# A change to a kernel

A Trainium2 kernel in Tile for eight cores. Each change is traced through the code before it is run; then its result is given, and at the end why.

## The inputs

From the reference program:

~~~python
kernel_name = 'mk_decoder_postln_d1_seqx_r8_0d24fe'
~~~

The reference program's inputs, by name, type and shape, before any split over the cores:

~~~text
x: bfloat16 [16, 100, 128]
ctx_1024: bfloat16 [16, 1444, 128]
L0_attn_Wh: bfloat16 [128, 128]
L0_attn_bh: bfloat16 [128]
L0_attn_Wq: bfloat16 [128, 128]
L0_attn_bq: bfloat16 [128]
L0_attn_Wk: bfloat16 [128, 128]
L0_attn_bk: bfloat16 [128]
L0_attn_Wv: bfloat16 [128, 128]
L0_attn_bv: bfloat16 [128]
L0_attn_beta: bfloat16 [128]
L0_attn_ln_w: bfloat16 [128]
L0_attn_ln_b: bfloat16 [128]
L0_attn_Wo: bfloat16 [128, 128]
L0_attn_bo: bfloat16 [128]
L0_xattn_qln_g: bfloat16 [128]
L0_xattn_qln_b: bfloat16 [128]
L0_xattn_kvln_g: bfloat16 [128]
L0_xattn_kvln_b: bfloat16 [128]
L0_xattn_Wq: bfloat16 [128, 128]
L0_xattn_Wk: bfloat16 [128, 128]
L0_xattn_Wv: bfloat16 [128, 128]
L0_xattn_Wg: bfloat16 [128, 128]
L0_xattn_bg: bfloat16 [128]
L0_xattn_Wo: bfloat16 [128, 128]
L0_ffn_Wr: bfloat16 [128, 8]
L0_ffn_Wg: bfloat16 [8, 128, 512]
L0_ffn_Wu: bfloat16 [8, 128, 512]
L0_ffn_Wd: bfloat16 [8, 512, 128]
~~~

## The kernel

This version passes the check below. Lines that stand in the diff are not repeated here, as marked.

~~~python
import math
import numpy as np
import ml_dtypes
import concourse.tile as tile
from concourse import bass, mybir
N_CORES = 8
NB = 2
NQ = 100
C = 128
NH = 16
KEYS = 1444
NT = 11
REM = KEYS - NT * 128
NE = 8
HID = 512
EPS = 1e-5
DEPTH_SCALE = 1.0 / math.sqrt(12)
F32 = mybir.dt.float32
BF16 = mybir.dt.bfloat16
ALU = mybir.AluOpType
# ... lines 21 to 29 stand in the diff
    j = np.arange(128)
# ... lines 31 to 42 stand in the diff
    return {"x": (ax, None, None), "ctx_1024": (ax, None, None)}
def kernel(tc, ins, outs):
    nc = tc.nc
    x, ctx, out = ins["x"], ins["ctx_1024"], outs[0]
    V, S, G, T = nc.vector, nc.scalar, nc.gpsimd, nc.tensor
    consts_d = nc.inline_tensor(_consts())
    from contextlib import ExitStack
# ... lines 50 to 56 stand in the diff
        def col(name):
            return ins[name][:].unsqueeze(1)
        xs = cp.tile([NQ, NB, C], BF16, name="xs")
        nc.sync.dma_start(out=xs[:], in_=x[:, :, :].rearrange("b n c -> n b c"))
        cst = cp.tile([128, C_END], BF16, name="cst")
# ... lines 62 to 110 stand in the diff
        wu = cp.tile([128, NE, HID], BF16, name="wu")
# ... lines 112 to 175 stand in the diff
            V.tensor_mul(at[:].rearrange("p (m h) -> p m h", h=NH),
                         p3[0:NQ, 0:128].rearrange("p (m h) -> p m h", h=NH),
# ... lines 178 to 380 stand in the diff
            cc.remote_dma_broadcast_einops(every[:], mine[:].rearrange("p b c -> p (b c)"), remote_sem=recv,
                                           repeat="R p f -> S p R f")
            cc.wait_inc(recv, 16, acquire=[every[:]])
        nc.sync.dma_start(out=out[:, :, :].rearrange("(r b) n c -> n r b c", b=NB),
                          in_=every[:].rearrange("p r (b c) -> p r b c", b=NB))
~~~

## The check

Each version is built for the chip and then run in the instruction-level simulator with its race detector on. The run must end, and the outputs must be finite and agree with the reference within bounds. A version can fail by a data race, a semaphore race, a deadlock, NaN or inf, wrong values, a read of memory that it has not written, or a refusal by the build. The simulator fills memory that was never written with NaN and refuses most reads of bytes that still belong to an earlier tile. Tile gives a tile its slot at its first write; tiles of one tag take their slots in the order in which the code first writes them, while other ready work may be reordered; a deadlock over slots is found when the kernel is built.

## Change 1, to the kernel above

~~~diff
--- before.py
+++ after.py
@@ -21,9 +21,8 @@
 ACT = mybir.ActivationFunctionType
 C_ID = 0
 C_M144 = 128
-C_SEL = C_M144 + 144
-C_QM = C_SEL + 144
-C_END = C_QM + 4
+C_HM = C_M144 + 144
+C_END = C_HM + 4
 def _consts():
     a = np.zeros((128, C_END), np.float32)
     a[:, C_ID:C_ID + 128] = np.eye(128)
@@ -31,12 +30,7 @@
     a[:, C_M144:C_M144 + 128] = (j[:, None] % NH) == (j[None, :] % NH)
     a[:, C_M144 + 128:C_M144 + 144] = (j[:, None] % NH) == np.arange(NH)[None, :]
     for i in range(4):
-        off = 9 * i if i < 3 else 0
-        for g in range(4):
-            for e in range(9):
-                a[32 * g + off + e, C_SEL + 36 * i + 9 * g + e] = 1.0
-    for i in range(4):
-        a[:, C_QM + i] = ((j % 32) // 8) == i
+        a[:, C_HM + i] = ((j % 32) // 8) == i
     return a.astype(ml_dtypes.bfloat16)
 def input_shard_spec():
     ax = ("core_a", "core_b", "hbm")
@@ -50,7 +44,7 @@
     with ExitStack() as es:
         cp = es.enter_context(tc.sbuf_pool(name="cp", bufs=1))
         wk = es.enter_context(tc.sbuf_pool(name="wk", bufs=2))
-        pp = es.enter_context(tc.sbuf_pool(name="pp", bufs=3))
+        pp = es.enter_context(tc.sbuf_pool(name="pp", bufs=4))
         ps = es.enter_context(tc.psum_pool(name="ps", bufs=2))
         def row(name):
             return ins[name][:].unsqueeze(0)
@@ -62,49 +56,46 @@
         S.dma_start(out=cst[:], in_=consts_d[:])
         ident = cst[:, C_ID:C_ID + 128]
         m144 = cst[:, C_M144:C_M144 + 144]
-        qmask = cst[:, C_QM:C_QM + 4]
+        hmask = cst[:, C_HM:C_HM + 4]
+        brow = cp.tile([1, 7, 128], BF16, name="brow")
+        BK, BQ, BV, BH, BETA, BO, BG = range(7)
+        for i, nm in enumerate(["attn_bk", "attn_bq", "attn_bv", "attn_bh", "attn_beta"]):
+            G.dma_start(out=brow[:, i, :], in_=row("L0_" + nm))
         wkvh = cp.tile([128, 3, 128], BF16, name="wkvh")
-        nc.sync.dma_start(out=wkvh[:, 0, :], in_=ins["L0_attn_Wk"][:, :])
-        S.dma_start(out=wkvh[:, 1, :], in_=ins["L0_attn_Wv"][:, :])
         wq = cp.tile([128, 128], BF16, name="wq")
-        nc.sync.dma_start(out=wq[:], in_=ins["L0_attn_Wq"][:, :])
-        S.dma_start(out=wkvh[:, 2, :], in_=ins["L0_attn_Wh"][:, :])
-        brow = cp.tile([2, 3, 128], BF16, name="brow")
-        G.memset(brow[:], 0.0)
-        bo_row = cp.tile([1, 128], BF16, name="bo_row")
-        bg_row = cp.tile([1, 128], BF16, name="bg_row")
-        bq_col = cp.tile([128, 1], BF16, name="bq_col")
-        G.dma_start(out=brow[0:1, 0, :], in_=row("L0_attn_bk"))
-        G.dma_start(out=brow[0:1, 1, :], in_=row("L0_attn_bv"))
-        G.dma_start(out=brow[0:1, 2, :], in_=row("L0_attn_bh"))
-        G.dma_start(out=brow[1:2, 2, :], in_=row("L0_attn_beta"))
-        G.dma_start(out=bq_col[:], in_=col("L0_attn_bq"))
+        xw = cp.tile([128, 5, 128], BF16, name="xw")
+        XQ, XK, XV, XG, XO = range(5)
         cx = cp.tile([128, 23, C], BF16, name="cx")
-        G.memset(cx[:, 11, :], 0.0)
-        groups = [(0, 4), (4, 4), (8, 3), (11, 1), (12, 4), (16, 4), (20, 3)]
+        wo = cp.tile([128, 128], BF16, name="wo")
+        lnw_b = cp.tile([NQ, 128], BF16, name="lnw_b")
+        lnb_b = cp.tile([NQ, 128], BF16, name="lnb_b")
+        lncol = cp.tile([128, 4], BF16, name="lncol")
         def load_ctx(b, t0, n, eng):
             s0 = 12 * b + t0
             eng.dma_start(out=cx[:, s0:s0 + n, :],
                           in_=ctx[b, 128 * t0:128 * (t0 + n), :].rearrange("(p t) d -> p t d", t=n))
+        V.memset(cx[:, 11, :], 0.0)
+        nc.sync.dma_start(out=wkvh[:, 0, :], in_=ins["L0_attn_Wk"][:, :])
+        nc.sync.dma_start(out=wq[:], in_=ins["L0_attn_Wq"][:, :])
+        nc.sync.dma_start(out=wkvh[:, 1, :], in_=ins["L0_attn_Wv"][:, :])
         load_ctx(0, 0, 4, nc.sync)
-        lnw_b = cp.tile([NQ, 128], BF16, name="lnw_b")
-        lnb_b = cp.tile([NQ, 128], BF16, name="lnb_b")
-        S.dma_start(out=lnw_b[:], in_=ins["L0_attn_ln_w"][:].partition_broadcast(NQ))
-        S.dma_start(out=lnb_b[:], in_=ins["L0_attn_ln_b"][:].partition_broadcast(NQ))
-        wo = cp.tile([128, 128], BF16, name="wo")
-        nc.sync.dma_start(out=wo[:], in_=ins["L0_attn_Wo"][:, :])
-        G.dma_start(out=bo_row[:], in_=row("L0_attn_bo"))
-        wraw = cp.tile([128, 5, 128], BF16, name="wraw")
-        for i, nm in enumerate(["Wq", "Wk", "Wv", "Wg", "Wo"]):
-            nc.sync.dma_start(out=wraw[:, i, :], in_=ins["L0_xattn_" + nm][:, :])
-        lncol = cp.tile([128, 4], BF16, name="lncol")
+        nc.sync.dma_start(out=wkvh[:, 2, :], in_=ins["L0_attn_Wh"][:, :])
+        nc.sync.dma_start(out=lnw_b[:], in_=ins["L0_attn_ln_w"][:].partition_broadcast(NQ))
+        nc.sync.dma_start(out=lnb_b[:], in_=ins["L0_attn_ln_b"][:].partition_broadcast(NQ))
+        nc.sync.dma_start(out=xw[:, XK, :], in_=ins["L0_xattn_Wk"][:, :])
+        nc.sync.dma_start(out=xw[:, XQ, :], in_=ins["L0_xattn_Wq"][:, :])
+        nc.sync.dma_start(out=xw[:, XV, :], in_=ins["L0_xattn_Wv"][:, :])
         for i, nm in enumerate(["kvln_g", "kvln_b", "qln_g", "qln_b"]):
             G.dma_start(out=lncol[:, i:i + 1], in_=col("L0_xattn_" + nm))
+        G.dma_start(out=brow[:, BO, :], in_=row("L0_attn_bo"))
+        G.dma_start(out=brow[:, BG, :], in_=row("L0_xattn_bg"))
+        nc.sync.dma_start(out=wo[:], in_=ins["L0_attn_Wo"][:, :])
         load_ctx(0, 4, 7, nc.sync)
+        nc.sync.dma_start(out=xw[:, XG, :], in_=ins["L0_xattn_Wg"][:, :])
+        nc.sync.dma_start(out=xw[:, XO, :], in_=ins["L0_xattn_Wo"][:, :])
         nc.sync.dma_start(out=cx[0:REM, 11, :], in_=ctx[0, 128 * NT:KEYS, :])
         nc.sync.dma_start(out=cx[64:64 + REM, 11, :], in_=ctx[1, 128 * NT:KEYS, :])
         load_ctx(1, 0, 11, nc.sync)
-        G.dma_start(out=bg_row[:], in_=row("L0_xattn_bg"))
         wr = cp.tile([128, NE], BF16, name="wr")
         nc.sync.dma_start(out=wr[:], in_=ins["L0_ffn_Wr"][:, :])
         wg = cp.tile([128, NE, HID], BF16, name="wg")
@@ -112,64 +103,72 @@
         wd = cp.tile([128, NE, HID], BF16, name="wd")
         for h in range(2):
             e = slice(4 * h, 4 * h + 4)
-            nc.sync.dma_start(out=wg[:, e, :], in_=ins["L0_ffn_Wg"][e, :, :].rearrange("e c h -> c e h"))
-            nc.sync.dma_start(out=wu[:, e, :], in_=ins["L0_ffn_Wu"][e, :, :].rearrange("e c h -> c e h"))
-            nc.sync.dma_start(out=wd[:, e, :], in_=ins["L0_ffn_Wd"][e, :, :].rearrange("e (p t) c -> p e (t c)", t=4))
-        ones2 = cp.tile([2, 128], BF16, name="ones2")
-        G.memset(ones2[:], 1.0)
-        neghalf = cp.tile([128, 8], F32, name="neghalf")
-        G.memset(neghalf[:], -0.5)
-        vext = cp.tile([128, 23, 4, 64], BF16, name="vext")
-        G.memset(vext[:], 0.0)
-        G.memset(vext[:, :, :, 0:36].rearrange("p t j (i e) -> p t j i e", e=9)[:, :, :, :, 8], 1.0)
-        kT = cp.tile([128, 23, 128], BF16, name="kT")
-        def psm():
-            return ps.tile([128, 512], F32, name="mm", tag="mm")
+            nc.sync.dma_start(out=wg[:, e, :], in_=ins["L0_ffn_Wg"][e].rearrange("e c h -> c e h"))
+            nc.sync.dma_start(out=wu[:, e, :], in_=ins["L0_ffn_Wu"][e].rearrange("e c h -> c e h"))
+            nc.sync.dma_start(out=wd[:, e, :].rearrange("p e (t c) -> p e t c", t=4),
+                              in_=ins["L0_ffn_Wd"][e].rearrange("e (p t) c -> p e t c", t=4))
+        ones = cp.tile([1, 2 * NQ], BF16, name="ones")
+        V.memset(ones[:], 1.0)
+        vo = cp.tile([NQ, NB, 144], BF16, name="vo")
+        V.memset(vo[:, :, 128:144], 1.0)
+        tw = cp.tile([1, 2], F32, name="tw")
+        S.activation(tw[:, 0:1], ones[:, 0:1], ACT.Sigmoid)
+        vext = cp.tile([128, 23, NH, 9], BF16, name="vext")
+        G.memset(vext[:, :, :, 8], 1.0)
+        xhT = cp.tile([128, 23, 128], BF16, name="xhT")
+        neghalf = cp.tile([128, 4], F32, name="neghalf")
+        V.memset(neghalf[:], -0.5)
+        def psm(nm="mm", shape=(128, 512), dt=F32):
+            return ps.tile(list(shape), dt, name=nm, tag="mm", bufs=3)
         def pss():
             return ps.tile([128, 2, 512], F32, name="ss", tag="ss")
-        wT = cp.tile([128, 5, 128], BF16, name="wT")
-        def weight_T():
-            pt = ps.tile([128, 5, 128], BF16, name="wTp", tag="mm")
-            for i in range(5):
-                T.transpose(pt[:, i, :], wraw[:, i, :], ident)
-            S.copy(out=wT[:], in_=pt[:])
         def bn(src, nm):
             st = wk.tile([NQ, 6], F32, name="st" + nm)
             mv = wk.tile([NQ, 2], F32, name="mv" + nm)
             V.bn_stats(st[:], src)
             V.bn_aggr(mv[:], st[:])
             return mv
-        def rsqrt(dst, src, n):
-            G.tensor_tensor(out=dst, in0=src, in1=neghalf[0:src.shape[0], 0:n], op=ALU.pow)
+        def rsqrt(dst, var, eps):
+            p, n = var.shape[0], var.shape[1]
+            ve = wk.tile([128, 4], F32, name="ve")
+            G.tensor_scalar_add(ve[0:p, 0:n], var, eps)
+            G.tensor_tensor(out=dst, in0=ve[0:p, 0:n], in1=neghalf[0:p, 0:n], op=ALU.pow)
+        ptx = psm("xTp", (128, NB, NQ), BF16)
+        for b in range(NB):
+            T.transpose(ptx[:, b, :], xs[:, b, :], ident[0:NQ, 0:NQ])
+        xT = cp.tile([128, NB, NQ], BF16, name="xT")
+        V.tensor_copy(xT[:], ptx[:])
+        pkv = pss()
+        pq = psm("pq")
+        for b in range(NB):
+            T.matmul(pkv[0:NQ, b, 0:128], lhsT=ones[:, 0:NQ], rhs=brow[:, BK, :], start=True, stop=False)
+            T.matmul(pkv[0:NQ, b, 0:128], lhsT=xT[:, b, :], rhs=wkvh[:, 0, :], start=False, stop=True)
+        T.matmul(pq[:, 0:200], lhsT=brow[:, BQ, :], rhs=ones[:], start=True, stop=False)
+        T.matmul(pq[:, 0:200], lhsT=wq[:], rhs=xT[:].rearrange("c b q -> c (b q)"), start=False, stop=True)
+        ks = cp.tile([NQ, NB, 128], BF16, name="ks")
+        S.activation(ks[:], pkv[0:NQ, :, 0:128], ACT.Sigmoid)
+        qT = cp.tile([128, NB, NQ], BF16, name="qT")
+        S.activation(qT[:].rearrange("c b q -> c (b q)"), pq[:, 0:200], ACT.Sigmoid)
+        S.activation(tw[:, 1:2], ks[0:1, 0, 0:1], ACT.Exp)
+        pvh = pss()
+        for b in range(NB):
+            T.matmul(pvh[0:NQ, b, 0:128], lhsT=ones[:, 0:NQ], rhs=brow[:, BV, :], start=True, stop=False)
+            T.matmul(pvh[0:NQ, b, 0:128], lhsT=xT[:, b, :], rhs=wkvh[:, 1, :], start=False, stop=True)
+        V.tensor_copy(vo[:, :, 0:128], pvh[0:NQ, :, 0:128])
+        for b in range(NB):
+            T.matmul(pvh[0:NQ, b, 128:256], lhsT=ones[:, 0:NQ], rhs=brow[:, BH, :], start=True, stop=False)
+            T.matmul(pvh[0:NQ, b, 128:256], lhsT=ones[:, 0:NQ], rhs=brow[:, BETA, :], start=False, stop=False)
+            T.matmul(pvh[0:NQ, b, 128:256], lhsT=xT[:, b, :], rhs=wkvh[:, 2, :], start=False, stop=True)
+        hw = cp.tile([NQ, NB, 128], F32, name="hw")
+        hb = cp.tile([NQ, NB, 128], F32, name="hb")
         def phase_a(b):
             xb = xs[:, b, :]
-            pt = ps.tile([128, NQ], BF16, name="xTp", tag="mm")
-            T.transpose(pt[:], xb, ident[0:NQ, 0:NQ])
-            xT = wk.tile([128, NQ], BF16, name="xT")
-            V.tensor_copy(xT[:], pt[:])
-            pa = pss()
-            kvh = pa[0:NQ, 0, 0:384]
-            T.matmul(kvh, lhsT=xT[:], rhs=wkvh[:].rearrange("c a j -> c (a j)"), start=True, stop=False)
-            T.matmul(kvh, lhsT=ones2[:, 0:NQ], rhs=brow[:].rearrange("c a j -> c (a j)"), start=False, stop=True)
-            qp = pa[:, 1, 0:NQ]
-            T.matmul(qp, lhsT=wq[:], rhs=xT[:], start=True, stop=True)
-            ks = wk.tile([NQ, 128], BF16, name="ks")
-            S.activation(ks[:], pa[0:NQ, 0, 0:128], ACT.Sigmoid)
-            qT = wk.tile([128, NQ], BF16, name="qTa")
-            S.activation(qT[:], qp, ACT.Sigmoid, bias=bq_col[:])
-            vo = wk.tile([NQ, 144], BF16, name="vo")
-            G.memset(vo[:, 128:144], 1.0)
-            V.tensor_copy(vo[:, 0:128], pa[0:NQ, 0, 128:256])
-            hw = wk.tile([NQ, 128], F32, name="hw")
-            V.tensor_mul(hw[:], pa[0:NQ, 0, 256:384], lnw_b[:])
-            hb = wk.tile([NQ, 128], F32, name="hb")
-            V.tensor_mul(hb[:], pa[0:NQ, 0, 256:384], lnb_b[:])
             p2 = psm()
-            T.matmul(p2[:, 0:144], lhsT=ks[:], rhs=vo[:], start=True, stop=True)
+            T.matmul(p2[:, 0:144], lhsT=ks[:, b, :], rhs=vo[:, b, :], start=True, stop=True)
             M = wk.tile([128, 144], BF16, name="M")
             V.tensor_mul(M[:], p2[:, 0:144], m144)
             p3 = psm()
-            T.matmul(p3[0:NQ, 0:144], lhsT=qT[:], rhs=M[:], start=True, stop=True)
+            T.matmul(p3[0:NQ, 0:144], lhsT=qT[:, b, :], rhs=M[:], start=True, stop=True)
             r = wk.tile([NQ, 16], F32, name="rden")
             V.reciprocal(r[:], p3[0:NQ, 128:144])
             at = wk.tile([NQ, 128], F32, name="at")
@@ -178,203 +177,271 @@
                          r[:].unsqueeze(1).to_broadcast([NQ, 8, NH]))
             mv = bn(at[:], "a")
             rs = wk.tile([NQ, 1], F32, name="rsa")
-            ve = wk.tile([NQ, 1], F32, name="vea")
-            V.tensor_scalar_add(ve[:], mv[:, 1:2], EPS)
-            rsqrt(rs[:], ve[:], 1)
-            V.scalar_tensor_tensor(at[:], in0=at[:], scalar=mv[:, 0:1], in1=hw[:], op0=ALU.subtract, op1=ALU.mult)
+            rsqrt(rs[:], mv[:, 1:2], EPS)
+            V.scalar_tensor_tensor(at[:], in0=at[:], scalar=mv[:, 0:1], in1=hw[:, b, :],
+                                   op0=ALU.subtract, op1=ALU.mult)
             gt = wk.tile([NQ, 128], BF16, name="gt")
-            V.scalar_tensor_tensor(gt[:], in0=at[:], scalar=rs[:], in1=hb[:], op0=ALU.mult, op1=ALU.add)
-            pg = ps.tile([128, NQ], BF16, name="gTp", tag="mm")
+            V.scalar_tensor_tensor(gt[:], in0=at[:], scalar=rs[:], in1=hb[:, b, :], op0=ALU.mult, op1=ALU.add)
+            pg = psm("gTp", (128, NQ), BF16)
             T.transpose(pg[:], gt[:], ident[0:NQ, 0:NQ])
             gT = wk.tile([128, NQ], BF16, name="gT")
             V.tensor_copy(gT[:], pg[:])
             p4 = psm()
-            T.matmul(p4[0:NQ, 0:128], lhsT=gT[:], rhs=wo[:], start=True, stop=False)
-            T.matmul(p4[0:NQ, 0:128], lhsT=ones2[0:1, 0:NQ], rhs=bo_row[:], start=False, stop=True)
+            T.matmul(p4[0:NQ, 0:128], lhsT=ones[:, 0:NQ], rhs=brow[:, BO, :], start=True, stop=False)
+            T.matmul(p4[0:NQ, 0:128], lhsT=gT[:], rhs=wo[:], start=False, stop=True)
             y = wk.tile([NQ, 128], F32, name="ya")
             V.scalar_tensor_tensor(y[:], in0=p4[0:NQ, 0:128], scalar=0.0, in1=xb, op0=ALU.max, op1=ALU.add)
             mv = bn(y[:], "b")
-            v2 = wk.tile([NQ, 2], F32, name="v2")
-            V.tensor_scalar(v2[:, 0:1], mv[:, 1:2], 1.0 + EPS, EPS * EPS, op0=ALU.mult, op1=ALU.add)
-            V.tensor_scalar_add(v2[:, 1:2], mv[:, 1:2], EPS)
             r2 = wk.tile([NQ, 2], F32, name="r2")
-            rsqrt(r2[:], v2[:], 2)
+            rsqrt(r2[:, 0:1], mv[:, 1:2], EPS * EPS / (1.0 + EPS))
+            rsqrt(r2[:, 1:2], mv[:, 1:2], EPS)
             z = wk.tile([NQ, 128], BF16, name="z")
             V.tensor_scalar(z[:], y[:], mv[:, 0:1], r2[:, 0:1], op0=ALU.subtract, op1=ALU.mult)
-            x1 = wk.tile([NQ, 128], F32, name="x1")
-            pz = ps.tile([128, NQ], BF16, name="zTp", tag="mm")
+            pz = psm("zTp", (128, NQ), BF16)
             T.transpose(pz[:], z[:], ident[0:NQ, 0:NQ])
             qn = wk.tile([128, NQ], BF16, name="qn")
-            V.tensor_scalar(qn[:], pz[:], lncol[:, 2:3], lncol[:, 3:4], op0=ALU.mult, op1=ALU.add)
-            p5 = psm()
-            T.matmul(p5[:, 0:NQ], lhsT=wT[:, 0, :], rhs=qn[:], start=True, stop=True)
-            qbd = wk.tile([128, 4, NQ], BF16, name="qbd")
-            V.tensor_mul(qbd[:], p5[:, 0:NQ].unsqueeze(1).to_broadcast([128, 4, NQ]),
-                         qmask.unsqueeze(2).to_broadcast([128, 4, NQ]))
+            V.tensor_scalar(qn[:], pz[:], lnf[:, 2:3], lnf[:, 3:4], op0=ALU.mult, op1=ALU.add)
+            return y, mv, r2, qn
+        def make_u(b, qn):
+            U = cp.tile([128, NH * NQ], BF16, name="U%d" % b)
+            for g in range(4):
+                if b == 0:
+                    if g % 2 == 0:
+                        u2 = pss()
+                    up = u2[:, g % 2, :]
+                else:
+                    up = psm()[:]
+                for i in range(4):
+                    T.matmul(up[:, NQ * i:NQ * i + NQ], lhsT=A[:, g, 128 * i:128 * i + 128], rhs=qn[:],
+                             start=True, stop=True)
+                dst = U[:, 400 * g:400 * g + 400]
+                if b == 0 and g % 2 == 0:
+                    S.copy(out=dst, in_=up[:, 0:400])
+                else:
+                    V.tensor_copy(dst, up[:, 0:400])
+            return U
+        def phase_b(b, y, mv, r2, qn):
+            x1 = cp.tile([NQ, 128], F32, name="x1_%d" % b)
             V.tensor_scalar(x1[:], y[:], mv[:, 0:1], r2[:, 1:2], op0=ALU.subtract, op1=ALU.mult)
             p6 = psm()
-            T.matmul(p6[0:NQ, 0:128], lhsT=qn[:], rhs=wT[:, 3, :], start=True, stop=False)
-            T.matmul(p6[0:NQ, 0:128], lhsT=ones2[0:1, 0:NQ], rhs=bg_row[:], start=False, stop=True)
-            gate = wk.tile([NQ, 128], F32, name="gate")
+            T.matmul(p6[0:NQ, 0:128], lhsT=ones[:, 0:NQ], rhs=brow[:, BG, :], start=True, stop=False)
+            T.matmul(p6[0:NQ, 0:128], lhsT=qn[:], rhs=wT[:, 1, :], start=False, stop=True)
+            gate = cp.tile([NQ, 128], F32, name="gate%d" % b)
             S.activation(gate[:], p6[0:NQ, 0:128], ACT.Tanh, scale=0.5)
             G.tensor_scalar(gate[:], gate[:], 1.0, 0.5, op0=ALU.add, op1=ALU.mult)
-            return x1, qbd, gate
+            return x1, gate
+        groups = [(0, 4), (4, 4), (8, 4), (12, 4), (16, 4), (20, 3)]
         def prep(gi):
             t0, n = groups[gi]
             st = wk.tile([128, 4, 6], F32, name="cst6")
             mv = wk.tile([128, 4, 2], F32, name="cmv")
+            rs = wk.tile([128, 4], F32, name="crs")
             for t in range(n):
                 V.bn_stats(st[:, t, :], cx[:, t0 + t, :])
                 V.bn_aggr(mv[:, t, :], st[:, t, :])
-            ve = wk.tile([128, 4], F32, name="cve")
-            V.tensor_scalar_add(ve[:, 0:n], mv[:, 0:n, 1], EPS)
-            rs = wk.tile([128, 4], F32, name="crs")
-            rsqrt(rs[:, 0:n], ve[:, 0:n], n)
+            rsqrt(rs[:, 0:n], mv[:, 0:n, 1], EPS)
             xh = wk.tile([128, 4, 128], BF16, name="xh")
             for t in range(n):
                 V.tensor_scalar(xh[:, t, :], cx[:, t0 + t, :], mv[:, t, 0:1], rs[:, t:t + 1],
                                 op0=ALU.subtract, op1=ALU.mult)
-            pt = ps.tile([128, 4, 128], BF16, name="xhTp", tag="mm")
+            pt = psm("xhTp", (128, 4, 128), BF16)
             for t in range(n):
                 T.transpose(pt[:, t, :], xh[:, t, :], ident)
-            xhT = wk.tile([128, 4, 128], BF16, name="xhT")
-            V.tensor_scalar(xhT[:, 0:n, :], pt[:, 0:n, :], lncol[:, 0:1], lncol[:, 1:2], op0=ALU.mult, op1=ALU.add)
-            pk = psm()
-            T.matmul(pk[:, 0:128 * n], lhsT=wT[:, 1, :], rhs=xhT[:, 0:n, :].rearrange("p t k -> p (t k)"),
-                     start=True, stop=True)
-            V.tensor_copy(kT[:, t0:t0 + n, :].rearrange("p t k -> p (t k)"), pk[:, 0:128 * n])
+            V.tensor_scalar(xhT[:, t0:t0 + n, :], pt[:, 0:n, :], lnf[:, 0:1], lnf[:, 1:2],
+                            op0=ALU.mult, op1=ALU.add)
+        def vproj(gi):
+            t0, n = groups[gi]
             pv = psm()
             for t in range(n):
-                T.matmul(pv[:, 128 * t:128 * t + 128], lhsT=xhT[:, t, :], rhs=wT[:, 2, :], start=True, stop=True)
-            for t in range(n):
-                V.tensor_copy(
-                    vext[:, t0 + t, :, 0:36].rearrange("p j (i e) -> p i j e", e=9)[:, :, :, 0:8],
-                    pv[:, 128 * t:128 * t + 128].rearrange("p (i j e) -> p i j e", i=4, j=4))
+                T.matmul(pv[:, 128 * t:128 * t + 128], lhsT=xhT[:, t0 + t, :], rhs=wT[:, 0, :], start=True, stop=True)
+            V.tensor_copy(vext[:, t0:t0 + n, :, 0:8],
+                          pv[:, 0:128 * n].rearrange("p (t h e) -> p t h e", h=NH, e=8))
         SC = 1.0 / math.sqrt(8.0)
-        def att_tile(slot, parts, acc):
-            P = pp.tile([128, NH, NQ], BF16, name="P")
+        HALF = 8 * NQ
+        def score(slot, half, parts):
+            P = pp.tile([128, HALF + 28], BF16, name="P")
+            G.memset(P[:, HALF:HALF + 28], 0.0)
             rows = parts[-1][1] + parts[-1][2]
-            for half in range(2):
-                sp = pss()
-                for g2 in range(2):
-                    g = 2 * half + g2
-                    for (b, k0, kn, kv, first, last) in parts:
-                        T.matmul(sp[k0:k0 + kn, g2, 0:400], lhsT=kT[32 * g:32 * g + 32, slot, k0:k0 + kn],
-                                 rhs=qbds[b][32 * g:32 * g + 32, :, :].rearrange("p i q -> p (i q)"),
-                                 start=True, stop=True, tile_position=(32 * g, k0))
-                S.activation(P[0:rows, 8 * half:8 * half + 8, :].rearrange("p (g i) q -> p g (i q)", g=2),
-                             sp[0:rows, :, 0:400], ACT.Exp, scale=SC)
+            sp = pss()
+            for g2 in range(2):
+                c0 = HALF * half + 400 * g2
+                for (b, k0, kn, kv, first, last) in parts:
+                    T.matmul(sp[k0:k0 + kn, g2, 0:400], lhsT=xhT[:, slot, k0:k0 + kn],
+                             rhs=Us[b][:, c0:c0 + 400], start=True, stop=True, tile_position=(0, k0))
+            S.activation(P[0:rows, 0:HALF].rearrange("p (g c) -> p g c", g=2), sp[0:rows, :, 0:400],
+                         ACT.Exp, scale=SC)
+            return P
+        def apply(slot, half, parts, P):
             for (b, k0, kn, kv, first, last) in parts:
-                for j in range(4):
-                    T.matmul(acc[b][32 * j:32 * j + 32, 0:300],
-                             lhsT=vext[k0:k0 + kv, slot, j, 0:32], rhs=P[k0:k0 + kv, j:j + 9:4, :],
-                             start=first, stop=last, tile_position=(k0, 32 * j), skip_group_check=True)
-                for j in range(4):
-                    T.matmul(acc[b][32 * j:32 * j + 32, 300:400],
-                             lhsT=vext[k0:k0 + kv, slot, j, 27:59], rhs=P[k0:k0 + kv, 12 + j, :],
-                             start=False, stop=last, tile_position=(k0, 32 * j), skip_group_check=True)
-        def post_attn(b, acc, x1, gate):
-            ob = wk.tile([128, 400], BF16, name="ob")
-            V.tensor_copy(ob[:], acc[:, 0:400])
-            pt = psm()
-            for i in range(4):
-                T.matmul(pt[0:NQ, 36 * i:36 * i + 36], lhsT=ob[:, 100 * i:100 * i + 100],
-                         rhs=cst[:, C_SEL + 36 * i:C_SEL + 36 * i + 36], start=True, stop=True)
-            t9 = pt[0:NQ, 0:144].rearrange("q (h e) -> q h e", e=9)
+                for h in range(8):
+                    hh = 8 * half + h
+                    T.matmul(acc[:, b, 9 * hh:9 * hh + 9], lhsT=P[k0:k0 + kv, NQ * h:NQ * h + 128],
+                             rhs=vext[k0:k0 + kv, slot, hh, :], start=(first and hh == 0 and b == 0), stop=last,
+                             tile_position=(k0, 0), skip_group_check=True)
+        def layernorm(y, dst):
+            mv = bn(y, "c")
+            rs = wk.tile([NQ, 1], F32, name="rsc")
+            rsqrt(rs[:], mv[:, 1:2], EPS)
+            V.tensor_scalar(dst, y, mv[:, 0:1], rs[:], op0=ALU.subtract, op1=ALU.mult)
+        def post_attn(b, x1, gate):
+            t9 = acc[0:NQ, b, :].rearrange("q (h e) -> q h e", e=9)
             r = wk.tile([NQ, NH], F32, name="rx")
             V.reciprocal(r[:], t9[:, :, 8])
             yg = wk.tile([NQ, NH, 8], F32, name="yg")
             V.tensor_mul(yg[:], t9[:, :, 0:8], r[:].unsqueeze(2).to_broadcast([NQ, NH, 8]))
             yb = wk.tile([NQ, 128], BF16, name="yb")
             V.tensor_mul(yb[:], yg[:].rearrange("q h e -> q (h e)"), gate[:])
-            py = ps.tile([128, NQ], BF16, name="yTp", tag="mm")
+            py = psm("yTp", (128, NQ), BF16)
             T.transpose(py[:], yb[:], ident[0:NQ, 0:NQ])
             yT = wk.tile([128, NQ], BF16, name="yT")
             V.tensor_copy(yT[:], py[:])
             po = psm()
-            T.matmul(po[0:NQ, 0:128], lhsT=yT[:], rhs=wT[:, 4, :], start=True, stop=True)
+            T.matmul(po[0:NQ, 0:128], lhsT=yT[:], rhs=wT[:, 2, :], start=True, stop=True)
             y = wk.tile([NQ, 128], F32, name="yx")
             V.tensor_add(y[:], po[0:NQ, 0:128], x1[:])
-            return layernorm(y, "x2")
-        def layernorm(y, nm, dst=None):
-            mv = bn(y[:], "c")
-            ve = wk.tile([NQ, 1], F32, name="vec")
-            V.tensor_scalar_add(ve[:], mv[:, 1:2], EPS)
-            rs = wk.tile([NQ, 1], F32, name="rsc")
-            rsqrt(rs[:], ve[:], 1)
-            if dst is None:
-                o = wk.tile([NQ, 128], F32, name="ln" + nm)
-                dst = o[:]
-            else:
-                o = None
-            V.tensor_scalar(dst, y[:], mv[:, 0:1], rs[:], op0=ALU.subtract, op1=ALU.mult)
-            return o
-        def ffn(b, x2, dst):
+            x2 = cp.tile([NQ, 128], F32, name="x2_%d" % b)
+            layernorm(y[:], x2[:])
+            return x2
+        def route(b, x2):
             xb = wk.tile([NQ, 128], BF16, name="x2b")
             V.tensor_copy(xb[:], x2[:])
-            px = ps.tile([128, NQ], BF16, name="x2Tp", tag="mm")
+            px = psm("x2Tp", (128, NQ), BF16)
             T.transpose(px[:], xb[:], ident[0:NQ, 0:NQ])
-            xT = wk.tile([128, NQ], BF16, name="x2T")
-            V.tensor_copy(xT[:], px[:])
+            xT2 = cp.tile([128, NQ], BF16, name="x2T%d" % b)
+            V.tensor_copy(xT2[:], px[:])
             pr = psm()
-            T.matmul(pr[0:NQ, 0:NE], lhsT=xT[:], rhs=wr[:], start=True, stop=True)
+            T.matmul(pr[0:NQ, 0:NE], lhsT=xT2[:], rhs=wr[:], start=True, stop=True)
             lg = wk.tile([NQ, NE], F32, name="lg")
             V.tensor_copy(lg[:], pr[0:NQ, 0:NE])
             mx = wk.tile([NQ, 8], F32, name="mx")
             V.max(mx[:], lg[:])
             nm = wk.tile([NQ, 1], F32, name="nmx")
-            V.tensor_scalar_mul(nm[:], mx[:, 0:1], -1.0)
-            ex = wk.tile([NQ, NE], F32, name="ex")
-            S.activation(ex[:], lg[:], ACT.Exp, bias=nm[:])
-            sm = wk.tile([NQ, 1], F32, name="smx")
-            cw = wk.tile([NQ, NE], F32, name="cw")
-            V.scalar_tensor_tensor(cw[:], in0=lg[:], scalar=mx[:, 1:2], in1=ex[:], op0=ALU.is_ge, op1=ALU.mult,
-                                   accum_out=sm[:])
-            rr = wk.tile([NQ, 1], F32, name="rr")
-            V.reciprocal(rr[:], sm[:])
-            V.tensor_scalar(cw[:], cw[:], rr[:], DEPTH_SCALE, op0=ALU.mult, op1=ALU.mult)
-            cur = x2
+            V.tensor_scalar(nm[:], mx[:, 0:1], mx[:, 1:2], -0.5, op0=ALU.add, op1=ALU.mult)
+            th = wk.tile([NQ, NE], F32, name="th")
+            S.activation(th[:], lg[:], ACT.Tanh, bias=nm[:])
+            mk = wk.tile([NQ, NE], F32, name="mk")
+            V.tensor_scalar(mk[:], lg[:], mx[:, 1:2], 0.5 * DEPTH_SCALE, op0=ALU.is_ge, op1=ALU.mult)
+            cw = wk.tile([NQ, NE], BF16, name="cw")
+            V.scalar_tensor_tensor(cw[:], in0=th[:], scalar=1.0, in1=mk[:], op0=ALU.add, op1=ALU.mult)
+            dg = wk.tile([NQ, NE, NQ], BF16, name="dg")
+            V.tensor_mul(dg[:], ident[0:NQ, 0:NQ].unsqueeze(1).to_broadcast([NQ, NE, NQ]),
+                         cw[:].unsqueeze(2).to_broadcast([NQ, NE, NQ]))
+            xc = cp.tile([128, NE, NQ], BF16, name="xc%d" % b)
+            for k in range(2):
+                pc = psm()
+                T.matmul(pc[:, 0:400], lhsT=xb[:], rhs=dg[:, 4 * k:4 * k + 4, :].rearrange("q e n -> q (e n)"),
+                         start=True, stop=True)
+                if b == 1 and k == 0:
+                    S.copy(out=xc[:, 4 * k:4 * k + 4, :].rearrange("c e n -> c (e n)"), in_=pc[:, 0:400])
+                else:
+                    V.tensor_copy(xc[:, 4 * k:4 * k + 4, :].rearrange("c e n -> c (e n)"), pc[:, 0:400])
+            return xT2, xc
+        def ffn(b, xT2, xc):
+            po = psm('facc')
             for e in range(NE):
                 pgu = pss()
                 for t in range(4):
-                    T.matmul(pgu[:, 0, NQ * t:NQ * t + NQ], lhsT=wg[:, e, t::4], rhs=xT[:], start=True, stop=True)
+                    T.matmul(pgu[:, 0, NQ * t:NQ * t + NQ], lhsT=wg[:, e, t::4], rhs=xT2[:], start=True, stop=True)
                 for t in range(4):
-                    T.matmul(pgu[:, 1, NQ * t:NQ * t + NQ], lhsT=wu[:, e, t::4], rhs=xT[:], start=True, stop=True)
-                th = wk.tile([128, 400], F32, name="th")
-                S.activation(th[:], pgu[:, 0, 0:400], ACT.Silu)
+                    T.matmul(pgu[:, 1, NQ * t:NQ * t + NQ], lhsT=wu[:, e, t::4], rhs=xc[:, e, :], start=True, stop=True)
+                sg = wk.tile([128, 400], BF16, name="sg")
+                S.activation(sg[:], pgu[:, 0, 0:400], ACT.Silu)
                 hh = wk.tile([128, 400], BF16, name="hh")
-                V.tensor_mul(hh[:], th[:], pgu[:, 1, 0:400])
-                pe = psm()
+                V.tensor_mul(hh[:], sg[:], pgu[:, 1, 0:400])
                 for t in range(4):
-                    T.matmul(pe[0:NQ, 0:128], lhsT=hh[:, NQ * t:NQ * t + NQ], rhs=wd[:, e, 128 * t:128 * t + 128],
-                             start=(t == 0), stop=(t == 3))
-                nx = wk.tile([NQ, 128], F32, name="facc")
-                V.scalar_tensor_tensor(nx[:], in0=pe[0:NQ, 0:128], scalar=cw[:, e:e + 1], in1=cur[:],
-                                       op0=ALU.mult, op1=ALU.add)
-                cur = nx
-            layernorm(cur, "x3", dst=dst)
-        weight_T()
-        st = [phase_a(0)]
+                    T.matmul(po[0:NQ, 0:128], lhsT=hh[:, NQ * t:NQ * t + NQ], rhs=wd[:, e, 128 * t:128 * t + 128],
+                             start=(e == 0 and t == 0), stop=(e == NE - 1 and t == 3))
+            return po
+        wkm = cp.tile([128, 4, 128], BF16, name="wkm")
+        A = cp.tile([128, 4, 512], BF16, name="A")
+        wT = cp.tile([128, 3, 128], BF16, name="wT")
+        lnf = cp.tile([128, 4], F32, name="lnf")
+        def weights():
+            G.tensor_mul(wkm[:], xw[:, XK, :].unsqueeze(1).to_broadcast([128, 4, 128]),
+                         hmask.unsqueeze(2).to_broadcast([128, 4, 128]))
+            for gp in range(2):
+                pa = pss()
+                for g2 in range(2):
+                    g = 2 * gp + g2
+                    T.matmul(pa[:, g2, :], lhsT=xw[32 * g:32 * g + 32, XQ, :],
+                             rhs=wkm[32 * g:32 * g + 32, :, :].rearrange("p i d -> p (i d)"),
+                             start=True, stop=True, tile_position=(32 * g, 0))
+                S.copy(out=A[:, 2 * gp:2 * gp + 2, :], in_=pa[:])
+            G.tensor_copy(lnf[:], lncol[:])
+            G.tensor_scalar_mul(lnf[:, 2:3], lnf[:, 2:3], (1.0 + EPS) ** -0.5)
+            pt = psm("wTp", (128, 3, 128), BF16)
+            for k, i in enumerate((XV, XG, XO)):
+                T.transpose(pt[:, k, :], xw[:, i, :], ident)
+            S.copy(out=wT[:], in_=pt[:])
+        for b in range(NB):
+            V.tensor_mul(hw[:, b, :], pvh[0:NQ, b, 128:256], lnw_b[:])
+            V.tensor_mul(hb[:, b, :], pvh[0:NQ, b, 128:256], lnb_b[:])
+        weights_done = False
+        weights()
+        a0 = phase_a(0)
+        Us = [make_u(0, a0[3]), None]
         prep(0)
-        st.append(phase_a(1))
-        qbds = [s[1] for s in st]
-        accs = [ps.tile([128, 512], F32, name="acc%d" % b, tag="acc") for b in range(2)]
+        acc = ps.tile([128, 2, 144], F32, name="acc", tag="acc", bufs=1)
+        steps = []
         for t in range(NT):
-            if t in (0, 4):
-                prep({0: 1, 4: 2}[t])
-            if t == 8:
+            for half in range(2):
+                steps.append((t, half, [(0, 0, 128, 128, t == 0, False)]))
+        for half in range(2):
+            steps.append((11, half, [(0, 0, 64, REM, False, True), (1, 64, 64, REM, True, False)]))
+        for t in range(NT):
+            for half in range(2):
+                steps.append((12 + t, half, [(1, 0, 128, 128, False, t == NT - 1)]))
+        st = [None, None]
+        state = {}
+        def fill(k):
+            if k == 1:
+                vproj(0)
+                st[0] = phase_b(0, *a0)
+            elif k == 2:
+                prep(1)
+            elif k == 4:
+                vproj(1)
+                state["a1"] = phase_a(1)
+            elif k == 8:
+                Us[1] = make_u(1, state["a1"][3])
+            elif k == 10:
+                prep(2)
+            elif k == 12:
+                st[1] = phase_b(1, *state["a1"])
+                vproj(2)
+            elif k == 16:
                 prep(3)
+            elif k == 18:
+                vproj(3)
+            elif k == 24:
                 prep(4)
-            att_tile(t, [(0, 0, 128, 128, t == 0, False)], accs)
-        att_tile(11, [(0, 0, 64, REM, False, True), (1, 64, 64, REM, True, False)], accs)
-        for t in range(NT):
-            if t in (0, 4):
-                prep({0: 5, 4: 6}[t])
-            att_tile(12 + t, [(1, 0, 128, 128, False, t == NT - 1)], accs)
+            elif k == 26:
+                vproj(4)
+            elif k == 28:
+                state["x2"] = post_attn(0, *st[0])
+            elif k == 32:
+                prep(5)
+            elif k == 34:
+                vproj(5)
+            elif k == 36:
+                state["r0"] = route(0, state["x2"])
+        pend = []
+        for k, (slot, half, parts) in enumerate(steps):
+            P = score(slot, half, parts)
+            pend.append((slot, half, parts, P))
+            if len(pend) > 2:
+                apply(*pend.pop(0))
+            fill(k)
+        for p in pend:
+            apply(*p)
         mine = cp.tile([NQ, NB, C], BF16, name="mine")
-        x2s = [post_attn(b, accs[b], st[b][0], st[b][2]) for b in range(2)]
-        for b in range(2):
-            ffn(b, x2s[b], mine[:, b, :])
+        x2s = [state["x2"], post_attn(1, *st[1])]
+        r1 = route(1, x2s[1])
+        for b, rr in ((0, state["r0"]), (1, r1)):
+            po = ffn(b, *rr)
+            y = wk.tile([NQ, 128], F32, name="yf")
+            V.tensor_add(y[:], po[0:NQ, 0:128], x2s[b][:])
+            layernorm(y[:], mine[:, b, :])
         every = cp.tile([NQ, N_CORES, NB * C], BF16, name="every")
         with tc.collective(replica_groups=[list(range(8))], shared_outs=[every[:]], sems=1) as cc:
             (recv,) = cc.sems
~~~

### Trace

1. Hunks in order.
 - Constants: C_SEL is dropped and C_QM becomes C_HM.
 - Pools: `pp` goes to 4 buffers.
 - Loads: `brow` becomes `[1,7,128]` and `xw` replaces `wraw`; queues are reordered.
 - Helpers: `ones`, `vo`, `xhT` and a new `vext` layout appear; `psm` has `bufs=3`; `rsqrt` adds eps itself.
 - Projections: both batches run up front in `pkv`, `pq`, `pvh`.
 - Queries: `make_u` folds Wq and Wk into `U`.
 - Context: `prep` is split from `vproj`, with six groups.
 - Attention: `att_tile` becomes `score`/`apply`, with P as lhsT and one `acc` tile for both batches.
 - Routing and FFN: tanh weights, `xc`, and one accumulator `facc`.
 - Driver: a 46-step list with `fill(k)` and `pend`.

2. Constants and PSUM space. C_HM = 272 and C_END = 276; `hmask` reads 272:276, written by the loop over i. PSUM: `mm` takes 3 banks, `ss` 2 x 2 = 4, `acc` 2*144*4 = 1152 bytes in one bank. The total is 8 of 8, so it fits.

3. Loads. Is every `brow` row written? The loop fills 0..4 in the order BK, BQ, BV, BH, BETA; BO and BG have their own DMAs. `xw` gets XK, XQ, XV, XG, XO. For `cx`, slots 0-3 and 4-10 come from batch 0, 12-22 from batch 1, and slot 11 is `V.memset` to zero before the two 36-row DMAs. Everything is covered before its read.

4. Projections. `pkv[0:NQ, b, 0:128]` puts each b in its own bank; bias with `start=True`, then weights. In `pvh`, does the second `start=True` at columns 128:256 damage columns 0:128? The PSUM page of the Trainium skill says the flag clears bits, not data, and `V.tensor_copy(vo[:, :, 0:128], ...)` comes earlier on the same banks, so Tile orders it. K=1 matmuls sit in rows also covered by the K=128 ones, so they are not disjoint row tiles. `vo[:, :, 128:144]` is memset to 1.

5. Slot order in `ss`: pkv, pvh, pa(0), pa(1), u2, u2, then sp. pa(1) needs pvh or pa(0) released; the hw/hb loop reading pvh stands before `weights()`. No cycle appears. In `mm`, `facc` stays open through one `ffn`, which otherwise allocates only `ss`.

6. Do the folded scores hold? A[c,g,128i+d] sums Wq[j,c]*Wk[j,d] over the 8 rows j of head 4g+i, since `hmask` selects `(j % 32)//8 == i`. U[d,q] then has head 4g+i at column 400g+100i. `score` reads 800*half+400*g2, heads 8*half..8*half+7, matching `hh = 8*half + h`. V features split `(h e)` in the same order. The A matmuls use row tiles 32g: g=0 and 1 go to banks 0 and 1 of one `pa`, g=2 and 3 to two other banks. Each row tile has its own bank here.

7. LayerNorm algebra. (1+EPS)*var+EPS^2 equals (1+EPS)*(var+EPS^2/(1+EPS)); the factor (1+EPS)^-0.5 goes into `lnf[:, 2:3]`, before `phase_a` reads it. Values agree.

8. Timing of `fill`. Step k's apply runs at k+2. Slot 4 scores at k=8, prep(1) at 2; slot 8 at 16, prep(2) at 10; slot 12 at 24, prep(3) at 16; slot 16 at 32, prep(4) at 24; slot 20 at 40, prep(5) at 32. vproj(0) at 1 precedes the apply at 2; vproj(5) at 34 precedes 42. Us[1] at 8 precedes slot 11 at 22. Batch 0's last steps 22 and 23 are applied at 24 and 25, before `post_attn(0)` at 28. P holds at most three live tiles of four. All reads follow writes.

9. P bounds. At h=7 the slice is 700:828, exactly HALF+28, with the tail zeroed by `G.memset`. Output partitions 100-127 are never read.

10. Accumulation bits. The only `start=True` is slot 0, half 0, hh 0, b 0. Its M is 128, so it clears the whole bank in all four quadrants; other column blocks overwrite first and add later. Batch 1's first write (slot 11) finds clear bits at columns 144..287. The sums are right if the writes land one after another.

11. Do they? Slot 11's step is `[(0, 0, 64, REM, False, True), (1, 64, 64, REM, True, False)]` with REM=36. For b=0, apply issues eight matmuls with lhsT `P[0:36, ...]`, `tile_position=(0, 0)`, into acc columns 0..71. Right after, b=1 issues eight with `P[64:100, ...]`, `tile_position=(64, 0)`, into columns 144..215. Those are two disjoint row tiles: 36 rows need two 32-row strips, rows 0-63 against 64-127.

12. Which banks? `acc = ps.tile([128, 2, 144], F32, ...)` is 1152 bytes, so both batches lie in one 2 KiB bank, and both outputs cover all four quadrants. The removed code had `accs = [... for b in range(2)]`, one padded bank per batch, so its two row tiles never met in a bank.

13. Is there an order between them? The TensorE page of the Trainium skill says tiles with different row groups run concurrently, starts about 4 ns apart. The PSUM page says different row tiles may not access one bank at once, that software must synchronise them, and that writes of 4 or more columns raise the collision error; here there are 9. Tile gives two TensorE instructions queue order only, which is not enough across row tiles. Between b=0's h=7 and b=1's h=0 the code puts no K=128 matmul. The same pair recurs for half 1. Disjoint columns do not help, since a collision is per bank and quadrant.

14. Remaining places. In `score` for slot 11 the tiles are (0,0) and (0,64): column tiles over the same rows, on separate partitions, which is permitted. Routing: nm = -(m1+m2)/2, so 0.5*(1+tanh((m1-m2)/2)) is the two-way softmax; `xc` carries the weight and DEPTH_SCALE. `facc` adds 32 full-K matmuls under one start. These hold.

15. Weighing. Shapes, values, slots and space close. The one open place is slot 11 in `apply`, where row tiles 0 and 64 write the shared `acc` bank with nothing ordering them. The forecast is a PSUM bank conflict reported as a race; the doubt left is whether the detector checks row tiles on one engine.

Verdict before the run: it fails with a data race (chance of passing: 17 in 100).

### Result

The version failed with a data race.

~~~text
concourse.bass_interp.WorkerRaceCondition: Worker process crashed during simulation: 1 (exit code 1), 2 (exit code 1), 3 (exit code 1), 4 (exit code 1), 5 (exit code 1), 6 (exit code 1), 7 (exit code 1), 8 (exit code 1)
Worker 1 raised bass_rust.PsumBankConflict: PSUM bank conflict (core 0): PE WRITE(acc_322) and the earlier PE WRITE(acc_322) both use PSUM bank 7, partitions 0-31, and nothing orders them: the earlier instruction is PE instruction #702 and engine PE is only synchronized with PE instructions through #634. PSUM collision: two Tensor Engine matmuls from different row tiles (stationary operands at SBUF partitions 0 and 64, tiling mode 64x128) write the same PSUM bank quadrant (partitions 0-127 and 0-127) without ordering. The PE array runs different row tiles of one tiling mode concurrently; on tr [cut]
Prior Instruction I-847 :  PE Matmult out=[dt.float32@acc_322_set+63:[[288, 128], [1, 9]]] in=[dt.bfloat16@vext_166_set+1647:[[3312, 36], [1, 9]], dt.bfloat16@P_802_set+700:[[828, 36], [1, 128]]] start_tensor_calc=False stop_tensor_calc=True tile_size=(64, 128) tile_position=(0, 0) ldweights=False  layer=timed_kernel
Current Instruction I-848 :  PE Matmult out=[dt.float32@acc_322_set+144:[[288, 128], [1, 9]]] in=[dt.bfloat16@vext_166_set+213552:[[3312, 36], [1, 9]], dt.bfloat16@P_802_set+52992:[[828, 36], [1, 128]]] start_tensor_calc=False stop_tensor_calc=False tile_size=(64, 128) tile_position=(64, 0) ldweights=False  layer=timed_kernel
Prior Instruction Traceback:
File "kernel.py", line 433, in kernel
apply(*pend.pop(0))
File "kernel.py", line 278, in apply
T.matmul(acc[:, b, 9 * hh:9 * hh + 9], lhsT=P[k0:k0 + kv, NQ * h:NQ * h + 128],
~~~

## Trying a fix

Steps 11 to 13 found it: I-847 is b=0, h=7 (`P_802_set+700`, tile (0, 0)); I-848 is b=1, h=0 (`acc_322_set+144`, tile (64, 0)); both write bank 7. The message is cut. Each batch needs its own bank and start flag, paid for by one `mm` bank.

~~~diff
--- before.py
+++ after.py
@@ -120,5 +120,5 @@
         V.memset(neghalf[:], -0.5)
         def psm(nm="mm", shape=(128, 512), dt=F32):
-            return ps.tile(list(shape), dt, name=nm, tag="mm", bufs=3)
+            return ps.tile(list(shape), dt, name=nm, tag="mm", bufs=2)
         def pss():
             return ps.tile([128, 2, 512], F32, name="ss", tag="ss")
@@ -277,5 +277,5 @@
                     hh = 8 * half + h
                     T.matmul(acc[:, b, 9 * hh:9 * hh + 9], lhsT=P[k0:k0 + kv, NQ * h:NQ * h + 128],
-                             rhs=vext[k0:k0 + kv, slot, hh, :], start=(first and hh == 0 and b == 0), stop=last,
+                             rhs=vext[k0:k0 + kv, slot, hh, :], start=(first and hh == 0), stop=last,
                              tile_position=(k0, 0), skip_group_check=True)
         def layernorm(y, dst):
@@ -285,5 +285,5 @@
             V.tensor_scalar(dst, y, mv[:, 0:1], rs[:], op0=ALU.subtract, op1=ALU.mult)
         def post_attn(b, x1, gate):
-            t9 = acc[0:NQ, b, :].rearrange("q (h e) -> q h e", e=9)
+            t9 = acc[0:NQ, b, 0:144].rearrange("q (h e) -> q h e", e=9)
             r = wk.tile([NQ, NH], F32, name="rx")
             V.reciprocal(r[:], t9[:, :, 8])
@@ -382,5 +382,5 @@
         Us = [make_u(0, a0[3]), None]
         prep(0)
-        acc = ps.tile([128, 2, 144], F32, name="acc", tag="acc", bufs=1)
+        acc = ps.tile([128, 2, 512], F32, name="acc", tag="acc", bufs=1)
         steps = []
         for t in range(NT):
~~~

A stride of 512 floats puts row tile 64 of batch 1 in another bank than row tile 0 of batch 0. PSUM stays at 2 + 4 + 2 = 8 banks. Batch 1 gets its own clearing start at slot 11, half 0. Two `mm` slots suffice, since each tile is consumed before the second next one is written and `facc` is held alone. Values in the part not yet run are the main remaining risk. Chance of passing: 88 in 100.

The patched version passed the check.

The patched version was not run on a chip. The patch cures the fault: batch 0's row tile at 0 and batch 1's at 64 now write different banks, in both halves. It adds no order between them. It gives up the third `mm` buffer and the single-bank `acc`. No run tested the `start`, `acc` or `bufs=2` edit alone. The printed code shows no other place to mend.

## Why change 1 failed

The rule that decides the case is in the PSUM page of the Trainium skill: different row tiles may not write one PSUM bank and quadrant at once, and software has to keep them apart. Queue order on TensorE does not do that. Before the change, `accs` gave each batch a bank of its own, so the two row tiles of slot 11 never shared one.

The hazard is real on a chip: that page reports error 1004 at 4 or more columns, and here there are 9 (not run).

The trace in hindsight. The forecast was right. Steps 11 to 13 decided it and hold: step 13 named the exact pair of matmuls that the message reports.

Recounted: 1152 bytes in the failing `acc`, 46 steps, slot 11 at steps 22 and 23 applied at 24 and 25, and 8*4 = 32 `facc` matmuls per batch. Step 2's total stays at 8 of 8 banks in the patched version, now as 2 + 4 + 2.

The result settles step 15's doubt: the detector does check row tiles within PE. The failing run stopped before the half 1 recurrence in step 13; the patched version parts the banks there too. Step 10's single `start=True` was sound while both batches shared a bank. With two banks, batch 1 needs its own, because the first flag clears bits in batch 0's bank alone.

To carry over. When matmuls of several row tiles may write one PSUM bank, as after a change that merges accumulators, list the row tile of every matmul that writes it. Two writes from disjoint row tiles of one tiling mode to the same quadrants of one bank need an order, even at disjoint columns; a bank each with its own first `start`, as here, also removes the conflict.
